# A change to a kernel

A Trainium2 kernel in Tile. Each change is traced through the code before it is run; then its result is given, and at the end why.

## The inputs

The reference program's inputs, by name, type and shape:

~~~text
L0_attn_x: float32 [8, 512, 128]
L0_attn_w_qkv: float32 [384, 128]
L0_attn_w_out: float32 [128, 128]
L0_ffn_ln1_g: float32 [128]
L0_ffn_ln1_b: float32 [128]
L0_ffn_ln2_g: float32 [128]
L0_ffn_ln2_b: float32 [128]
L0_ffn_w_qkv: float32 [128, 384]
L0_ffn_w_o: float32 [128, 128]
L0_ffn_w_gate: float32 [128, 8]
L0_ffn_w1: float32 [8, 128, 512]
L0_ffn_b1: float32 [8, 512]
L0_ffn_w2: float32 [8, 512, 128]
L0_ffn_b2: float32 [8, 128]
~~~

## The kernel

This version passes the check below. Lines that stand in the diff are not repeated here, as marked.

~~~python
from collections import deque
from contextlib import ExitStack
import concourse.bass as bass
import concourse.tile as tile
from concourse import mybir
from concourse.masks import make_identity
from concourse._compat import with_exitstack
F32 = mybir.dt.float32
BF16 = mybir.dt.bfloat16
AF = mybir.ActivationFunctionType
ALU = mybir.AluOpType
AX = mybir.AxisListType
PSUM = bass.MemoryType.PSUM
P = 128
# ... lines 15 to 28 stand in the diff
    tc: tile.TileContext,
    x: bass.AP,
    a_w_qkv: bass.AP,
    a_w_out: bass.AP,
    ln1_g: bass.AP,
    ln1_b: bass.AP,
    ln2_g: bass.AP,
    ln2_b: bass.AP,
    f_w_qkv: bass.AP,
    f_w_o: bass.AP,
    w_gate: bass.AP,
    w1: bass.AP,
    b1: bass.AP,
    w2: bass.AP,
    b2: bass.AP,
    out: bass.AP,
):
    nc = tc.nc
    cp = ctx.enter_context(tc.tile_pool(name="const", bufs=1))
    keep = ctx.enter_context(tc.tile_pool(name="keep", bufs=1))
# ... lines 49 to 81 stand in the diff
    for e in range(E):
        nc.gpsimd.memset(rev[:, :, e], float(E - e))
    NV = E * NF + 4
    rows = cp.tile([NV, P], F32, name="rows")
    nc.scalar.dma_start(rows[0 : E * NF, :], b1.rearrange("e (c p) -> (e c) p", p=P))
    for i, v in enumerate((ln1_g, ln1_b, ln2_g, ln2_b)):
        nc.scalar.dma_start(rows[E * NF + i : E * NF + i + 1, :], v.rearrange("(o p) -> o p", o=1))
    pr = small("prow")
    nc.tensor.transpose(pr[:, 0:NV], rows, ident[0:NV, 0:NV])
    cols = cp.tile([P, NV], F32, name="cols")
    nc.vector.tensor_copy(cols, pr[:, 0:NV])
    b1_sb = cols[:, 0 : E * NF].rearrange("p (e c) -> p e c", c=NF)
    lnp = cols[:, E * NF : NV]
    wg_sb = cp.tile([P, E], F32, name="wg_sb")
# ... lines 96 to 135 stand in the diff
            nc.vector.bn_aggr(mv[:, t, :], st[:, t, :])
        nc.gpsimd.tensor_scalar(rstd, mv[:, :, 1], EPS, None, ALU.add)
        nc.gpsimd.tensor_tensor(rstd, rstd, nhalf, ALU.pow)
        for t in range(NT):
            eng.tensor_scalar(
# ... lines 141 to 200 stand in the diff
                    py[:, t * P : (t + 1) * P], oT[:, t * P : (t + 1) * P], wo[L],
                    start=True, stop=True,
                )
# ... lines 204 to 234 stand in the diff
            for t in range(NT):
                nc.tensor.matmul(
                    pl[:, t * E : (t + 1) * E], xfT[:, b, t * P : (t + 1) * P], wg_sb,
                    start=True, stop=True,
                )
            lg, pr, mx, sm = g("lg"), g("pr"), g("gmx", 1), g("gsm", 1)
            nc.vector.tensor_copy(lg.rearrange("p t e -> p (t e)"), pl[:, 0 : NT * E])
# ... lines 242 to 248 stand in the diff
            cur, tops, hits = pr, [], []
            for k in range(2):
                m, hit, key = g(f"m{k}", 1), g(f"hit{k}"), g(f"key{k}", 1)
                nc.vector.tensor_reduce(out=m, in_=cur, axis=AX.X, op=ALU.max)
                nc.vector.tensor_tensor(hit, cur, bc(m), ALU.is_equal)
                nc.vector.tensor_tensor(hit, hit, rev, ALU.mult)
                nc.vector.tensor_reduce(out=key, in_=hit, axis=AX.X, op=ALU.max)
                nc.vector.tensor_tensor(hit, hit, bc(key), ALU.is_equal)
                tops.append(m)
                hits.append(hit)
                if k == 0:
                    cur = g("rest")
                    nc.vector.scalar_tensor_tensor(cur, hit, -2.0, pr, ALU.mult, ALU.add)
            nc.vector.tensor_tensor(tops[0], tops[0], tops[1], ALU.add)
            nc.vector.reciprocal(tops[0], tops[0])
# ... lines 264 to 519 stand in the diff
            gb = mp.tile([P, E * S], F32, tag="gb", name=f"gb{b}")
            nc.sync.dma_start(
                gb, gates_d[b].rearrange("e s -> (e s)").partition_broadcast(P)
            )
            return gT, gb
        def hidden(b, e):
            hT = mp.tile([P, NF, S], F32, tag="hT", name=f"hT{b}_{e}", bufs=3)
            for c2 in range(NF // 2):
                t = big(f"h{b}_{e}_{c2}")
                for j in range(2):
                    c = 2 * c2 + j
                    nc.tensor.matmul(
                        t[:, j, :], w1_sb[:, e, c * P : (c + 1) * P], xfT[:, b, :],
                        start=True, stop=True,
                    )
                for j in range(2):
                    c = 2 * c2 + j
                    nc.scalar.activation(
                        hT[:, c, :], t[:, j, :], AF.Gelu_apprx_tanh, bias=b1_sb[:, e, c : c + 1], scale=1.0
                    )
            return hT
        gates = {0: load_gates(0)}
        hTs = {(0, 0): hidden(0, 0)}
        acc = None
        for b in range(B):
            if b + 1 < B:
                gates[b + 1] = load_gates(b + 1)
            gT, gb = gates.pop(b)
            acc = mp.tile([P, S], F32, tag="acc", name=f"acc{b}")
            pb = small(f"pb{b}")
            nc.tensor.matmul(pb, b2_sb, gT, start=True, stop=True)
            nc.scalar.copy(acc, pb)
            for e in range(E):
                nxt = (b, e + 1) if e + 1 < E else (b + 1, 0)
                if nxt[0] < B:
                    hTs[nxt] = hidden(*nxt)
                hT = hTs.pop((b, e))
                py = small(f"pe{b}_{e}")
                for c in range(NF):
                    nc.tensor.matmul(
                        py, w2_sb[:, e, c, :], hT[:, c, :], start=(c == 0), stop=(c == NF - 1)
                    )
                tmp = mp.tile([P, S], F32, tag="tmp", name=f"tmp{b}_{e}")
                nc.vector.tensor_tensor(tmp, py, gb[:, e * S : (e + 1) * S], ALU.mult)
                nc.gpsimd.tensor_tensor(acc, acc, tmp, ALU.add)
            pt = small(f"pf{b}")
            for t in range(NT):
                nc.tensor.transpose(pt[:, t * P : (t + 1) * P], acc[:, t * P : (t + 1) * P], ident)
            r = mp.tile([P, NT, D], F32, tag="rf", name=f"rf{b}")
            nc.vector.tensor_tensor(
                r.rearrange("p t d -> p (t d)"), pt, xsum[:, b].rearrange("p t d -> p (t d)"), ALU.add
            )
            y = mp.tile([P, NT, D], F32, tag="y", name=f"y{b}")
            layer_norm(mp, r, y, f"f{b}", nc.vector)
            nc.sync.dma_start(out[b].rearrange("(t p) d -> p t d", p=P), y)
_INS = [
    'L0_attn_x', 'L0_attn_w_qkv', 'L0_attn_w_out', 'L0_ffn_ln1_g', 'L0_ffn_ln1_b',
    'L0_ffn_ln2_g', 'L0_ffn_ln2_b', 'L0_ffn_w_qkv', 'L0_ffn_w_o', 'L0_ffn_w_gate',
    'L0_ffn_w1', 'L0_ffn_b1', 'L0_ffn_w2', 'L0_ffn_b2',
]
_OUTS = [((8, 512, 128), 'float32')]
def kernel(**inputs):
    import numpy as _np
    import concourse.bacc as _bacc
    import concourse.tile as _tile
    from concourse import mybir as _mybir
    from concourse.bass_utils import run_bass_kernel_spmd as _run
    nc = _bacc.Bacc("TRN2", target_bir_lowering=False, num_devices=1)
    arrays, args = {}, []
    for name in _INS:
        a = _np.ascontiguousarray(inputs[name])
        arrays[f"in_{name}_dram"] = a
        args.append(nc.dram_tensor(f"in_{name}_dram", a.shape, _mybir.dt.from_np(a.dtype), kind="ExternalInput").ap())
    for i, (shape, dtype) in enumerate(_OUTS):
        dt = _mybir.dt.from_np(_np.dtype(dtype))
        args.append(nc.dram_tensor(f"out_{i}_dram", shape, dt, kind="ExternalOutput").ap())
    with _tile.TileContext(nc) as tc:
        attn_moe_kernel(tc, *args)
    r = _run(nc, [arrays], core_ids=[0])
    got = tuple(r.results[0][f"out_{i}_dram"] for i in range(len(_OUTS)))
    return got[0]
~~~

## The check

Each version is built for the chip and then run in the instruction-level simulator with its race detector on. The run must end, and the outputs must be finite and agree with the reference within bounds. A version can fail by a data race, a semaphore race, a deadlock, NaN or inf, wrong values, a read of memory that it has not written, or a refusal by the build. The simulator fills memory that was never written with NaN and refuses most reads of bytes that still belong to an earlier tile. Tile gives a tile its slot at its first write; tiles of one tag take their slots in the order in which the code first writes them, while other ready work may be reordered; a deadlock over slots is found when the kernel is built.

## Change 1, to the kernel above

~~~diff
--- before.py
+++ after.py
@@ -15,14 +15,14 @@
 B, S, D = 8, 512, 128
 NT = S // P
 H, HD = 16, 8
-HG = 4
-NG = H // HG
+R = 4
 HP = 32
 E, F = 8, 512
 NF = F // P
 EPS = 1e-5
 NEG = -1e30
 SCALE = HD ** -0.5
+LAG = 16
 @with_exitstack
 def attn_moe_kernel(
     ctx: ExitStack,
@@ -49,33 +49,49 @@
     ps = ctx.enter_context(tc.tile_pool(name="ps", bufs=2, space=PSUM))
     dram = ctx.enter_context(tc.tile_pool(name="dram", bufs=1, space=bass.MemoryType.DRAM))
     def big(name):
-        return ps.tile([P, 2, 512], F32, tag="big", name=name, bufs=3)
+        return ps.tile([P, 2, 512], F32, tag="big", name=name, bufs=2)
     def small(name):
-        return ps.tile([P, 512], F32, tag="small", name=name, bufs=2)
+        return ps.tile([P, 512], F32, tag="small", name=name, bufs=4)
     ident = cp.tile([P, P], F32, name="ident")
     make_identity(nc, ident)
-    ident_b = cp.tile([P, P], BF16, name="ident_b")
-    nc.vector.tensor_copy(ident_b, ident)
-    mask_f = cp.tile([P, 2, 2, P], F32, name="mask_f")
-    nc.gpsimd.memset(mask_f, 0.0)
-    nc.gpsimd.affine_select(
-        out=mask_f[:, :, 0, :], in_=mask_f[:, :, 0, :], compare_op=ALU.is_ge, fill=NEG,
-        base=0, pattern=[[0, 2], [1, P]], channel_multiplier=-1,
+    masks = cp.tile([P, 2, 4, P], BF16, name="masks")
+    eye = cp.tile([P, 2, HP], BF16, name="eye")
+    with tc.tile_pool(name="mload", bufs=1) as ml:
+        mask_f = ml.tile([P, 2, 4, P], F32, name="mask_f")
+        eye_f = ml.tile([P, 2, HP], F32, name="eye_f")
+        nc.gpsimd.memset(mask_f, 0.0)
+        nc.gpsimd.memset(eye_f, 0.0)
+        for r in range(R):
+            g = slice(HP * r, HP * (r + 1))
+            nc.gpsimd.affine_select(
+                out=mask_f[g, 0], in_=mask_f[g, 0], compare_op=ALU.is_ge, fill=NEG,
+                base=0, pattern=[[-HP, 4], [1, P]], channel_multiplier=-1,
+            )
+            nc.gpsimd.affine_select(
+                out=mask_f[g, 1], in_=mask_f[g, 1], compare_op=ALU.is_ge, fill=NEG,
+                base=0, pattern=[[HP, 4], [-1, P]], channel_multiplier=1,
+            )
+            nc.gpsimd.affine_select(
+                out=eye_f[g], in_=eye_f[g], compare_op=ALU.not_equal, fill=1.0,
+                base=0, pattern=[[0, 2], [-1, HP]], channel_multiplier=1,
+            )
+        nc.vector.tensor_copy(
+            masks.rearrange("p a c m -> p (a c m)"), mask_f.rearrange("p a c m -> p (a c m)")
+        )
+        nc.vector.tensor_copy(eye.rearrange("p a i -> p (a i)"), eye_f.rearrange("p a i -> p (a i)"))
+    GT, LT = 0, 1
+    kmask = cp.tile([P, 4], F32, name="kmask")
+    nc.vector.tensor_reduce(
+        out=kmask, in_=ident.rearrange("p (r v d) -> p v r d", r=R, v=4), axis=AX.XY, op=ALU.add
     )
-    nc.gpsimd.affine_select(
-        out=mask_f[:, :, 1, :], in_=mask_f[:, :, 1, :], compare_op=ALU.is_ge, fill=NEG,
-        base=0, pattern=[[0, 2], [-1, P]], channel_multiplier=1,
+    augp = cp.tile([P, 4], F32, name="augp")
+    nc.vector.tensor_reduce(
+        out=augp, in_=ident.rearrange("p (r w d) -> p d w r", r=R, w=4)[:, 0], axis=AX.X, op=ALU.add
     )
-    mask = cp.tile([P, 4 * P], BF16, name="mask")
-    nc.vector.tensor_copy(mask, mask_f.rearrange("p a b k -> p (a b k)"))
-    aug4 = cp.tile([P, HG], F32, name="aug4")
-    nc.gpsimd.memset(aug4, 0.0)
-    nc.gpsimd.affine_select(
-        out=aug4, in_=aug4, compare_op=ALU.not_equal, fill=-1.0,
-        base=-HD, pattern=[[-HP, HG]], channel_multiplier=1,
-    )
-    aug = cp.tile([P, 1], F32, name="aug")
-    nc.vector.tensor_reduce(out=aug, in_=aug4, axis=AX.X, op=ALU.add)
+    aug = cp.tile([P, 4], F32, name="aug")
+    nc.vector.tensor_scalar(aug, augp, -1.0, None, ALU.mult)
+    def aug_of(v):
+        return (v + 2) % 4
     nhalf = cp.tile([P, NT], F32, name="nhalf")
     nc.gpsimd.memset(nhalf, -0.5)
     rev = cp.tile([P, NT, E], F32, name="rev")
@@ -96,40 +112,27 @@
     nc.scalar.dma_start(wg_sb, w_gate)
     b2_sb = cp.tile([E, D], F32, name="b2_sb")
     nc.scalar.dma_start(b2_sb, b2)
-    wq, wk, wv, wo = [], [], [], []
-    for L in range(2):
-        for lst, nm in ((wq, "wq"), (wk, "wk")):
-            t = cp.tile([P, H, HP], F32, name=f"{nm}{L}")
-            nc.gpsimd.memset(t, 0.0)
-            lst.append(t)
-        wv.append(cp.tile([P, D], F32, name=f"wv{L}"))
-        wo.append(cp.tile([P, D], F32, name=f"wo{L}"))
+    w_in = [cp.tile([P, 3, D], F32, name=f"w_in{L}") for L in range(2)]
+    wo = [cp.tile([P, D], F32, name=f"wo{L}") for L in range(2)]
     with tc.tile_pool(name="wload", bufs=1) as wl:
         w0 = wl.tile([P, 4, D], F32, name="w0")
         nc.sync.dma_start(w0[:, 0:3, :], a_w_qkv.rearrange("(c p) d -> p c d", p=P))
         nc.sync.dma_start(w0[:, 3, :], a_w_out)
-        w3 = wl.tile([P, 3, D], F32, name="w3")
-        nc.scalar.dma_start(w3, f_w_qkv.rearrange("d (c o) -> d c o", c=3))
+        nc.scalar.dma_start(w_in[1], f_w_qkv.rearrange("d (c o) -> d c o", c=3))
         nc.scalar.dma_start(wo[1], f_w_o)
         pw = small("pw")
         for c in range(4):
             nc.tensor.transpose(pw[:, c * P : (c + 1) * P], w0[:, c, :], ident)
-        nc.vector.tensor_copy(wq[0][:, :, 0:HD], pw[:, 0:P].rearrange("p (h d) -> p h d", h=H))
-        nc.vector.tensor_copy(wk[0][:, :, 0:HD], pw[:, P : 2 * P].rearrange("p (h d) -> p h d", h=H))
-        nc.scalar.copy(wv[0], pw[:, 2 * P : 3 * P])
+        nc.vector.tensor_copy(w_in[0].rearrange("p c o -> p (c o)"), pw[:, 0 : 3 * P])
         nc.scalar.copy(wo[0], pw[:, 3 * P : 4 * P])
-        nc.vector.tensor_copy(wq[1][:, :, 0:HD], w3[:, 0, :].rearrange("p (h d) -> p h d", h=H))
-        nc.vector.tensor_copy(wk[1][:, :, 0:HD], w3[:, 1, :].rearrange("p (h d) -> p h d", h=H))
-        nc.vector.tensor_copy(wv[1], w3[:, 2, :])
-    w1_sb = keep.tile([P, E, F], F32, name="w1_sb")
-    w2_sb = keep.tile([P, E, NF, D], F32, name="w2_sb")
     xsum = keep.tile([P, B, NT, D], F32, name="xsum")
     xfT = keep.tile([P, B, S], F32, name="xfT")
+    w1_sb = keep.tile([P, E, F], F32, name="w1_sb")
     gates_d = dram.tile([B, E, S], F32, name="gates_d")
     def layer_norm(pool, src, dst, name, eng):
-        st = pool.tile([P, NT, 6], F32, tag="st", name=f"st_{name}")
-        mv = pool.tile([P, NT, 2], F32, tag="mv", name=f"mv_{name}")
-        rstd = pool.tile([P, NT], F32, tag="rstd", name=f"rstd_{name}")
+        st = pool.tile([P, NT, 6], F32, tag="st", name=f"st_{name}", bufs=2)
+        mv = pool.tile([P, NT, 2], F32, tag="mv", name=f"mv_{name}", bufs=2)
+        rstd = pool.tile([P, NT], F32, tag="rstd", name=f"rstd_{name}", bufs=2)
         for t in range(NT):
             nc.vector.bn_stats(st[:, t, :], src[:, t, :])
         for t in range(NT):
@@ -141,60 +144,74 @@
                 dst[:, t, :], src[:, t, :], mv[:, t, 0:1], rstd[:, t : t + 1],
                 ALU.subtract, ALU.mult,
             )
-    with tc.tile_pool(name="att", bufs=2) as ap:
+    with tc.tile_pool(name="att", bufs=2) as ap, tc.manual_schedule(
+        engines={mybir.EngineType.PE}
+    ):
         vbuf = []
         for i in range(2):
-            t = ap.tile([P, NT, H, HP], F32, name=f"vbuf{i}", bufs=1)
+            t = ap.tile([P, NT, R, 4, HP], F32, name=f"vbuf{i}", bufs=1)
             nc.gpsimd.memset(t, 0.0)
-            nc.gpsimd.memset(t[:, :, :, HD : HD + 1], 1.0)
+            for v in range(4):
+                c = 16 + v % 2
+                nc.gpsimd.memset(t[:, :, :, v, c : c + 1], 1.0)
             vbuf.append(t)
-        mxbuf = []
-        for i in range(3):
-            t = ap.tile([P, NT, P], F32, name=f"mxbuf{i}", bufs=1)
-            nc.gpsimd.memset(t, 0.0)
-            mxbuf.append(t)
-        xin, x1, actT, osb = {}, {}, {}, {}
+        mxbuf = {}
+        for vp in range(2):
+            for i in range(2):
+                t = ap.tile([P, NT, P], F32, name=f"mxbuf{vp}_{i}", bufs=1)
+                nc.gpsimd.memset(t, 0.0)
+                mxbuf[vp, i] = t
+        xin, x1, actT, osb, qc, kv = {}, {}, {}, {}, {}, {}
         def load_x(b):
             xin[b] = ap.tile([P, NT, D], F32, tag="xin", name=f"xin{b}", bufs=3)
             nc.sync.dma_start(xin[b], x[b].rearrange("(t p) d -> p t d", p=P))
-        load_x(0)
-        load_x(1)
-        def pre(L, b, vi):
-            a = ap.tile([P, S], F32, tag="actT", name=f"actT{L}_{b}", bufs=4)
-            actT[L, b] = a
+        def pre(L, b, n):
             if L == 0:
                 src = xin[b]
             else:
                 src = ap.tile([P, NT, D], F32, tag="xh", name=f"xh{b}")
                 layer_norm(ap, x1[b], src, f"a{b}", nc.gpsimd)
-                yield
+                yield 5
             pt = small(f"pt{L}_{b}")
             for t in range(NT):
                 nc.tensor.transpose(pt[:, t * P : (t + 1) * P], src[:, t, :], ident)
+            a = ap.tile([P, S], F32, tag="actT", name=f"actT{L}_{b}")
             if L == 0:
                 nc.scalar.copy(a, pt)
             else:
                 nc.scalar.activation(a, pt, AF.Identity, bias=lnp[:, 1:2], scale=lnp[:, 0:1])
-            yield
+            yield 2
+            pq, pk = small(f"pq{L}_{b}"), small(f"pk{L}_{b}")
+            nc.tensor.matmul(pq, w_in[L][:, 0, :], a, start=True, stop=True)
+            nc.tensor.matmul(pk, w_in[L][:, 1, :], a, start=True, stop=True)
+            q = ap.tile([P, S], F32, tag="qc", name=f"qc{L}_{b}", bufs=3)
+            k = ap.tile([P, 4, S], F32, tag="kv", name=f"kv{L}_{b}", bufs=3)
+            nc.scalar.copy(q, pq)
+            for v in range(4):
+                w = aug_of(v)
+                nc.scalar.activation(
+                    k[:, v, :], pk, AF.Identity, bias=aug[:, w : w + 1], scale=kmask[:, v : v + 1]
+                )
+            qc[L, b], kv[L, b], actT[L, b] = q, k, a
+        def values(L, b, n):
             pv = small(f"pvp{L}_{b}")
             for t in range(NT):
                 nc.tensor.matmul(
-                    pv[:, t * P : (t + 1) * P], a[:, t * P : (t + 1) * P], wv[L],
+                    pv[:, t * P : (t + 1) * P], actT[L, b][:, t * P : (t + 1) * P], w_in[L][:, 2, :],
                     start=True, stop=True,
                 )
-            nc.vector.tensor_copy(
-                vbuf[vi].rearrange("p t h c -> p (t h) c")[:, :, 0:HD],
-                pv.rearrange("p (u d) -> p u d", d=HD),
-            )
-            osb[L, b] = ap.tile([P, NT, D], F32, tag="osb", name=f"osb{L}_{b}", bufs=3)
-            yield
+            vd = vbuf[n % 2].rearrange("p t r v c -> p (t r) v c")
+            vs = pv.rearrange("p (u i w d) -> p u i w d", i=2, w=2, d=HD)
+            for w in range(2):
+                nc.vector.tensor_copy(vd[:, :, w::2, HD * w : HD * (w + 1)], vs[:, :, :, w, :])
+            osb[L, b] = ap.tile([P, NT, D], F32, tag="osb", name=f"osb{L}_{b}")
         def project(L, b, resid, dst):
             po = small(f"po{L}_{b}")
             for t in range(NT):
                 nc.tensor.transpose(po[:, t * P : (t + 1) * P], osb[L, b][:, t, :], ident)
-            oT = ap.tile([P, S], F32, tag="oT", name=f"oT{L}_{b}")
+            oT = ap.tile([P, S], F32, tag="oh", name=f"oT{L}_{b}", bufs=3)
             nc.scalar.copy(oT, po)
-            yield
+            yield 2
             py = small(f"py{L}_{b}")
             for t in range(NT):
                 nc.tensor.matmul(
@@ -204,31 +221,29 @@
             nc.vector.tensor_tensor(
                 dst.rearrange("p t d -> p (t d)"), py, resid.rearrange("p t d -> p (t d)"), ALU.add
             )
-            yield
         def post0(b):
-            r = ap.tile([P, NT, D], F32, tag="r", name=f"r0_{b}")
+            r = ap.tile([P, NT, D], F32, tag="r", name=f"r0_{b}", bufs=1)
             yield from project(0, b, xin[b], r)
-            x1[b] = ap.tile([P, NT, D], F32, tag="x1", name=f"x1_{b}", bufs=3)
+            x1[b] = ap.tile([P, NT, D], F32, tag="x1", name=f"x1_{b}", bufs=4)
             layer_norm(ap, r, x1[b], f"o{b}", nc.gpsimd)
-            yield
         def post1(b):
-            r = ap.tile([P, NT, D], F32, tag="r", name=f"r1_{b}")
+            r = ap.tile([P, NT, D], F32, tag="r", name=f"r1_{b}", bufs=1)
             yield from project(1, b, x1[b], r)
             nc.gpsimd.tensor_tensor(xsum[:, b], x1[b], r, ALU.add)
             xh = ap.tile([P, NT, D], F32, tag="xh", name=f"xm{b}")
             layer_norm(ap, r, xh, f"m{b}", nc.gpsimd)
-            yield
+            yield 6
             pt = small(f"ptm{b}")
             for t in range(NT):
                 nc.tensor.transpose(pt[:, t * P : (t + 1) * P], xh[:, t, :], ident)
             nc.scalar.activation(
                 xfT[:, b, :], pt, AF.Identity, bias=lnp[:, 3:4], scale=lnp[:, 2:3]
             )
-            yield
+            yield 2
             yield from gating(b)
         def gating(b):
             def g(nm, w=E):
-                return ap.tile([P, NT, w], F32, tag=nm, name=f"{nm}{b}")
+                return ap.tile([P, NT, w], F32, tag=nm, name=f"{nm}{b}", bufs=1)
             def bc(t):
                 return t.to_broadcast([P, NT, E])
             pl = small(f"pl{b}")
@@ -242,7 +257,7 @@
             nc.vector.tensor_reduce(out=mx, in_=lg, axis=AX.X, op=ALU.max)
             nc.vector.tensor_tensor(lg, lg, bc(mx), ALU.subtract)
             nc.scalar.activation(pr, lg, AF.Exp)
-            yield
+            yield 2
             nc.vector.tensor_reduce(out=sm, in_=pr, axis=AX.X, op=ALU.add)
             nc.vector.reciprocal(sm, sm)
             nc.vector.tensor_tensor(pr, pr, bc(sm), ALU.mult)
@@ -264,256 +279,223 @@
             nc.vector.tensor_tensor(hits[0], hits[0], hits[1], ALU.add)
             nc.vector.tensor_tensor(pr, pr, hits[0], ALU.mult)
             nc.vector.tensor_tensor(pr, pr, bc(tops[0]), ALU.mult)
-            yield
+            yield 6
             pg = small(f"pg{b}")
             for t in range(NT):
-                nc.tensor.matmul(
-                    pg[0:E, t * P : (t + 1) * P], pr[:, t, :], ident, start=True, stop=True
-                )
+                nc.tensor.transpose(pg[0:E, t * P : (t + 1) * P], pr[:, t, :], ident)
             gT = ap.tile([E, S], F32, tag="gT", name=f"gT{b}")
             nc.vector.tensor_copy(gT, pg[0:E, :])
             nc.sync.dma_start(gates_d[b], gT)
-            yield
-        class Unit:
-            def __init__(self, n, L, b, g, vi):
-                self.L, self.b, self.g, self.v = L, b, g, vbuf[vi]
-                self.name = f"{L}_{b}_{g}"
-                self.mx = mxbuf[n % 3]
-                self.pt = []
-            def qk(self):
-                L, a = self.L, actT[self.L, self.b]
-                t = big(f"qk{self.name}")
-                for i, w in enumerate((wq[L], wk[L])):
-                    nc.tensor.matmul(
-                        t[:, i, :], w[:, self.g * HG : (self.g + 1) * HG, :].rearrange("p h c -> p (h c)"),
-                        a, start=True, stop=True,
+        def a_tiles(L):
+            if L == 0:
+                return [
+                    ([(0, 0, 0, P), (1, P, 0, 2 * P)], [(GT, 0, 2, 2 * P), (LT, P, 1, 0)],
+                     [(0, 1, 0, P), (1, 1, P, 2 * P)]),
+                    ([(2, 0, P, 2 * P), (3, 2 * P, 2 * P, 2 * P)],
+                     [(GT, P, 2, 2 * P), (LT, 0, 2, 2 * P)], [(2, 2, 0, 2 * P)]),
+                ]
+            return [
+                ([(0, 0, 0, P), (1, P, 0, 2 * P)], [(GT, 0, 2, 2 * P)],
+                 [(0, 1, 0, P), (1, 1, P, 2 * P)]),
+                ([(2, 0, 0, 3 * P)], [(GT, 2 * P, 1, 0)], [(2, 1, 0, 3 * P)]),
+                ([(3, 0, 0, 4 * P)], [(GT, 3 * P, 1, 0)], [(3, 1, 0, 4 * P)]),
+            ]
+        def b_tiles(L):
+            if L == 0:
+                return [
+                    ([(0, 0, 0, 2 * P), (1, 2 * P, P, 2 * P)],
+                     [(LT, 0, 2, 2 * P), (GT, P, 2, 2 * P)]),
+                    ([(2, 0, 2 * P, 2 * P), (3, 2 * P, 3 * P, P)],
+                     [(LT, 0, 2, 2 * P), (GT, P, 1, 0)]),
+                ]
+            return [
+                ([(0, 0, 0, 4 * P)], [(LT, 0, 1, 0)]),
+                ([(1, 0, P, 3 * P)], [(LT, 0, 1, 0)]),
+                ([(2, 0, 2 * P, 2 * P), (3, 2 * P, 3 * P, P)], [(LT, 0, 2, 2 * P)]),
+            ]
+        def scores(dst, r, lhs, rhs, parts, masked):
+            g = slice(HP * r, HP * (r + 1))
+            ops = []
+            for n, (blk, c0, o0, w) in enumerate(parts):
+                ops.append(lambda blk=blk, c0=c0, o0=o0, w=w, n=n: nc.tensor.matmul(
+                    dst[:, c0 : c0 + w], lhs[g, blk * P : (blk + 1) * P], rhs[g, o0 : o0 + w],
+                    start=(n == 0), stop=False,
+                ))
+            for m, (kind, c0, n, step) in enumerate(masked):
+                for c in range(4):
+                    s0 = c0 + HP * c
+                    if n == 1:
+                        o, e = dst[:, s0 : s0 + HP], eye[g, 0, :]
+                    else:
+                        o = dst.rearrange("p (n w) -> p n w", w=step)[:, 0:2, s0 : s0 + HP]
+                        e = eye[g]
+                    ops.append(lambda o=o, e=e, c=c, kind=kind, last=(
+                        m == len(masked) - 1 and c == 3
+                    ): nc.tensor.matmul(
+                        o, masks[g, kind, c, :], e, start=False, stop=last,
+                    ))
+            return ops
+        class Pair:
+            def __init__(self, n, L, b, vp):
+                self.L, self.b, self.vp = L, b, vp
+                self.name = f"{L}_{b}_{vp}"
+                self.vb = vbuf[n % 2]
+                self.mx = mxbuf[vp, n % 2]
+                self.pt = {}
+                nA = len(a_tiles(L))
+                self.steps = [(vv, i, pr) for vv in range(2) for i in range(nA) for pr in range(2)]
+            def a_ops(self, k):
+                vv, i, pr = self.steps[k]
+                v = 2 * self.vp + vv
+                parts, masked, reds = a_tiles(self.L)[i]
+                t = big(f"sa{self.name}_{k}")
+                ops = [
+                    scores(t[:, j, :], 2 * pr + j, qc[self.L, self.b],
+                           kv[self.L, self.b][:, v, :], parts, masked)
+                    for j in range(2)
+                ]
+                def after():
+                    c = 8 * aug_of(v)
+                    m = self.mx.rearrange("p q (r c) -> p r q c", c=HP)[:, 2 * pr : 2 * pr + 2, :, c]
+                    for q0, nq, c0, w in reds:
+                        nc.vector.tensor_reduce(
+                            out=m[:, :, q0 : q0 + nq],
+                            in_=t[:, :, c0 : c0 + w] if nq == 1
+                            else t.rearrange("p j (q k) -> p j q k", q=nq),
+                            axis=AX.X, op=ALU.max,
+                        )
+                return ops, after
+            def b_ops(self, k):
+                vv, i, pr = self.steps[k]
+                pr = 1 - pr
+                v = 2 * self.vp + vv
+                parts, masked = b_tiles(self.L)[i]
+                w = parts[-1][1] + parts[-1][3]
+                if (vv, i) not in self.pt:
+                    self.pt[vv, i] = ap.tile(
+                        [P, R, w], F32, tag=f"p{i}_{w}", name=f"p{self.name}_{vv}_{i}",
+                        bufs=3 if i < 2 else 2
                     )
-                self.qT = ap.tile([P, S], F32, tag="qT", name=f"qT{self.name}", bufs=3)
-                self.kT = ap.tile([P, S], F32, tag="kT", name=f"kT{self.name}", bufs=3)
-                nc.scalar.copy(self.qT, t[:, 0, :])
-                nc.scalar.activation(self.kT, t[:, 1, :], AF.Identity, bias=aug, scale=1.0)
-            def a_steps(self):
-                if self.L == 0:
-                    return [(self.a_win, (i, pr)) for i in range(2) for pr in range(2)]
-                return [(self.a_causal, (q, pr)) for q in ((0, 1), (2,), (3,)) for pr in range(2)]
-            def mx_out(self, pr, q0, nq):
-                v = self.mx[:, q0 : q0 + nq, :].rearrange("p q (h c) -> p h q c", c=HP)
-                return v[:, 2 * pr : 2 * pr + 2, :, HD]
-            def a_win(self, half, pr):
-                t = big(f"sa{self.name}_{half}_{pr}")
-                off = P if half == 0 else 0
-                w = 4 * P - off
-                for j in range(2):
-                    nc.tensor.matmul(t[:, j, 0:w], ident_b, mask[:, off:], start=True, stop=False)
-                for i in range(2):
-                    qb = 2 * half + i
-                    k0 = max(0, qb - 1) * P
-                    k1 = (qb + 1) * P
-                    c0 = max(0, i * 2 * P - off)
+                pt = self.pt[vv, i]
+                ts = [small(f"sb{self.name}_{k}_{j}") for j in range(2)]
+                ops = [
+                    scores(ts[j], 2 * pr + j, kv[self.L, self.b][:, v, :], self.qm, parts, masked)
+                    for j in range(2)
+                ]
+                def after():
                     for j in range(2):
-                        r = slice(HP * (2 * pr + j), HP * (2 * pr + j + 1))
-                        nc.tensor.matmul(
-                            t[:, j, c0 : c0 + k1 - k0],
-                            self.qT[r, qb * P : (qb + 1) * P], self.kT[r, k0:k1],
-                            start=False, stop=(i == 1),
+                        nc.scalar.activation(
+                            pt[:, 2 * pr + j, :], ts[j][:, 0:w], AF.Exp, scale=SCALE
                         )
-                if half == 0:
-                    nc.vector.tensor_reduce(
-                        out=self.mx_out(pr, 0, 1), in_=t[:, :, 0:P], axis=AX.X, op=ALU.max
-                    )
-                    nc.vector.tensor_reduce(
-                        out=self.mx_out(pr, 1, 1), in_=t[:, :, P : 3 * P], axis=AX.X, op=ALU.max
-                    )
-                else:
-                    nc.vector.tensor_reduce(
-                        out=self.mx_out(pr, 2, 2),
-                        in_=t.rearrange("p j (q k) -> p j q k", q=2), axis=AX.X, op=ALU.max,
-                    )
-            def a_causal(self, qbs, pr):
-                t = big(f"sa{self.name}_{qbs[0]}_{pr}")
-                c0 = 0
-                for qb in qbs:
-                    w = (qb + 1) * P
-                    for j in range(2):
-                        r = slice(HP * (2 * pr + j), HP * (2 * pr + j + 1))
-                        nc.tensor.matmul(
-                            t[:, j, c0 : c0 + w],
-                            self.qT[r, qb * P : (qb + 1) * P], self.kT[r, 0:w],
-                            start=True, stop=False,
-                        )
-                    for j in range(2):
-                        nc.tensor.matmul(
-                            t[:, j, c0 + w - P : c0 + w], ident_b, mask[:, P : 2 * P],
-                            start=False, stop=True,
-                        )
-                    c0 += w
-                c0 = 0
-                for qb in qbs:
-                    w = (qb + 1) * P
-                    nc.vector.tensor_reduce(
-                        out=self.mx_out(pr, qb, 1), in_=t[:, :, c0 : c0 + w], axis=AX.X, op=ALU.max
-                    )
-                    c0 += w
+                return ops, after
             def b_prep(self):
                 pm = small(f"pm{self.name}")
                 for q in range(NT):
                     nc.tensor.transpose(pm[:, q * P : (q + 1) * P], self.mx[:, q, :], ident)
                 self.qm = ap.tile([P, S], F32, tag="qm", name=f"qm{self.name}")
-                nc.vector.tensor_tensor(self.qm, pm, self.qT, ALU.add)
-            def key_tiles(self):
-                if self.L == 0:
-                    return [
-                        [(0, 0, 0, 2 * P), (1, 2 * P, P, 2 * P)],
-                        [(2, 0, 2 * P, 2 * P), (3, 2 * P, 3 * P, P)],
-                    ]
-                return [
-                    [(0, 0, 0, 4 * P)],
-                    [(1, 0, P, 3 * P)],
-                    [(2, 0, 2 * P, 2 * P), (3, 2 * P, 3 * P, P)],
-                ]
-            def b_steps(self):
-                return [(self.b_tile, (i, pr)) for i in range(len(self.key_tiles())) for pr in range(2)]
-            def b_tile(self, i, pr):
-                blocks = self.key_tiles()[i]
-                w = blocks[-1][1] + blocks[-1][3]
-                if pr == 0:
-                    self.pt.append(
-                        ap.tile([P, HG, w], F32, tag=f"p{i}_{w}", name=f"p{self.name}_{i}",
-                                bufs=2)
-                    )
-                pt = self.pt[i]
-                t = big(f"sb{self.name}_{i}_{pr}")
-                win = self.L == 0
-                if win:
-                    for j in range(2):
-                        nc.tensor.matmul(t[:, j, 0:w], ident_b, mask[:, 0:w], start=True, stop=False)
-                for kb, c0, q0, n in blocks:
-                    for j in range(2):
-                        r = slice(HP * (2 * pr + j), HP * (2 * pr + j + 1))
-                        nc.tensor.matmul(
-                            t[:, j, c0 : c0 + n],
-                            self.kT[r, kb * P : (kb + 1) * P], self.qm[r, q0 : q0 + n],
-                            start=not win, stop=win and kb == blocks[-1][0],
-                        )
-                    for j in range(0 if win else 2):
-                        nc.tensor.matmul(
-                            t[:, j, c0 : c0 + P], ident_b, mask[:, 0:P], start=False, stop=True
-                        )
-                nc.scalar.activation(pt[:, 2 * pr : 2 * pr + 2, :], t[:, :, 0:w], AF.Exp, scale=SCALE)
-            def c(self):
-                po = small(f"pc{self.name}")
-                where = {}
-                for i, blocks in enumerate(self.key_tiles()):
-                    for kb, c0, q0, n in blocks:
-                        where[kb] = (i, c0, q0, n)
-                def mm(kb, q0, n, start, stop):
-                    i, c0, f0, _ = where[kb]
-                    for j in range(HG):
-                        nc.tensor.matmul(
-                            po[HP * j : HP * (j + 1), q0 : q0 + n],
-                            self.v[:, kb, self.g * HG + j, :],
-                            self.pt[i][:, j, c0 + q0 - f0 : c0 + q0 - f0 + n],
-                            start=start, stop=stop,
-                        )
-                if self.L == 0:
-                    mm(0, 0, P, True, True)
-                    for qb in range(1, NT):
-                        mm(qb - 1, qb * P, P, True, False)
-                        mm(qb, qb * P, P, False, True)
-                else:
-                    for kb in range(NT):
-                        mm(kb, kb * P, S - kb * P, kb == 0, kb == NT - 1)
-                self.oT = ap.tile([P, S], F32, tag="oh", name=f"oh{self.name}")
-                nc.scalar.copy(self.oT, po)
-                self.pt = None
+                nc.vector.tensor_tensor(self.qm, pm, qc[self.L, self.b], ALU.add)
+            def c(self, vv):
+                v = 2 * self.vp + vv
+                if vv == 0:
+                    self.po = small(f"pc{self.name}")
+                for i, (parts, _) in enumerate(b_tiles(self.L)):
+                    for n, (kb, c0, q0, w) in enumerate(parts):
+                        first = vv == 0 and i == 0 and n == 0
+                        last = vv == 1 and kb == NT - 1
+                        split = self.L == 0 and vv == 0 and kb > 0 and w > P
+                        for o in (0, P) if split else (0,):
+                            m = P if split else w
+                            for r in range(R):
+                                nc.tensor.matmul(
+                                    self.po[HP * r : HP * (r + 1), q0 + o : q0 + o + m],
+                                    self.vb[:, kb, r, v, :],
+                                    self.pt[vv, i][:, r, c0 + o : c0 + o + m],
+                                    start=first, stop=last,
+                                )
+                if vv == 1:
+                    self.oT = ap.tile([P, S], F32, tag="oh", name=f"oh{self.name}", bufs=3)
+                    nc.scalar.copy(self.oT, self.po)
+                    self.pt = None
             def d(self):
                 tr = small(f"tr{self.name}")
                 for q in range(NT):
                     nc.tensor.transpose(
                         tr[:, q * P : (q + 1) * P], self.oT[:, q * P : (q + 1) * P], ident
                     )
-                v = tr.rearrange("p (u c) -> p u c", c=HP)
-                rs = ap.tile([P, NT * HG, 1], F32, tag="rs", name=f"rs{self.name}")
-                nc.vector.reciprocal(rs, v[:, :, HD : HD + 1])
-                o = osb[self.L, self.b][:, :, self.g * HG * HD : (self.g + 1) * HG * HD]
+                u = tr.rearrange("p (u c) -> p u c", c=HP)
+                rs = ap.tile([P, NT * R, 2, 1], F32, tag="rs", name=f"rs{self.name}")
+                nc.vector.reciprocal(rs[:, :, :, 0], u[:, :, 16:18])
+                o = osb[self.L, self.b].rearrange("p q (r v d) -> p (q r) v d", r=R, v=4)
                 nc.vector.tensor_tensor(
-                    o.rearrange("p q (h d) -> p q h d", d=HD),
-                    tr.rearrange("p (q h c) -> p q h c", q=NT, c=HP)[:, :, :, 0:HD],
-                    rs.rearrange("p (q h) o -> p q h o", h=HG).to_broadcast([P, NT, HG, HD]),
-                    ALU.mult,
+                    o[:, :, 2 * self.vp : 2 * self.vp + 2, :],
+                    u[:, :, 0:16].rearrange("p u (v d) -> p u v d", v=2),
+                    rs.to_broadcast([P, NT * R, 2, HD]), ALU.mult,
                 )
-        sets = [s for i in range(B + 1) for s in ((0, i), (1, i - 1)) if 0 <= s[1] < B]
-        units = [
-            Unit(n * NG + g, L, b, g, n % 2) for n, (L, b) in enumerate(sets) for g in range(NG)
-        ]
-        bg = deque()
-        done = set()
-        def job(key, gen):
-            yield from gen
-            done.add(key)
-        def step():
-            while bg:
+        sets = [(0, 0), (0, 1)]
+        for b in range(B):
+            if b + 2 < B:
+                sets.append((0, b + 2))
+            sets.append((1, b))
+        pairs, events = [], {}
+        def at(t, f):
+            events.setdefault(t, []).append(f)
+        def run(gen):
+            def go(t):
                 try:
-                    next(bg[0])
-                    return
+                    at(t + next(gen), go)
                 except StopIteration:
-                    bg.popleft()
-        def need(key):
-            while key not in done:
-                step()
-        bg.append(job(("pre", sets[0]), pre(*sets[0], 0)))
-        need(("pre", sets[0]))
-        units[0].qk()
-        n_units = len(units)
-        for i in range(n_units + 2):
-            ua = units[i] if i < n_units else None
-            ub = units[i - 1] if 0 <= i - 1 < n_units else None
-            uc = units[i - 2] if 0 <= i - 2 < n_units else None
-            if ua is not None and ua.g == 0:
-                n = i // NG
-                if n < len(sets) and sets[n][0] == 0 and sets[n][1] + 2 < B:
-                    load_x(sets[n][1] + 2)
-                if n in (0, 1):
-                    if n == 0:
-                        nc.sync.dma_start(w1_sb, w1.rearrange("e d f -> d e f"))
-                    else:
-                        nc.sync.dma_start(w2_sb, w2.rearrange("e (c p) d -> p e c d", p=P))
-            if ua is not None and ua.g == 2 and i // NG + 1 < len(sets):
-                n = i // NG + 1
-                bg.append(job(("pre", sets[n]), pre(*sets[n], n % 2)))
-            a = deque(ua.a_steps()) if ua is not None else deque()
-            bb = deque(ub.b_steps()) if ub is not None else deque()
-            if a:
-                f, args = a.popleft()
-                f(*args)
-            if ub is not None:
-                ub.b_prep()
-            k = 0
-            while a or bb:
-                if bb:
-                    f, args = bb.popleft()
-                    f(*args)
-                if a:
-                    f, args = a.popleft()
-                    f(*args)
-                if k == 1 and uc is not None:
-                    uc.c()
-                if k >= 1:
-                    step()
-                k += 1
-            if i + 1 < n_units:
-                nu = units[i + 1]
-                need(("pre", (nu.L, nu.b)))
-                nu.qk()
-            if uc is not None:
-                if k <= 1:
-                    uc.c()
-                uc.d()
-                if uc.g == NG - 1:
-                    bg.append(job(("post", (uc.L, uc.b)), (post0, post1)[uc.L](uc.b)))
-        while bg:
-            step()
+                    pass
+            return go
+        atiles, t = [], 0
+        for n, (L, b) in enumerate(sets):
+            n_tiles = len(a_tiles(L)) * 4
+            if n > 0:
+                at(max(t - (9 if (L, b) == (1, 0) else 13), 0), run(pre(L, b, n)))
+            if L == 0 and n > 0:
+                at(max(t - 40, 0), lambda _, b=b: load_x(b))
+            at(t + 3, lambda _, n=n, L=L, b=b: values(L, b, n))
+            for vp in range(2):
+                p = Pair(n, L, b, vp)
+                pairs.append(p)
+                atiles += [(p, k) for k in range(n_tiles)]
+                t += n_tiles
+                at(t + 1, lambda _, p=p: p.b_prep())
+                at(t + LAG, lambda _, p=p: p.c(0))
+                at(t + LAG + 1, lambda _, p=p: p.c(1))
+                at(t + LAG + 2, lambda _, p=p: p.d())
+                if vp == 1:
+                    at(t + LAG + 4, run((post0, post1)[L](b)))
+        at(20, lambda _: nc.sync.dma_start(w1_sb, w1.rearrange("e d f -> d e f")))
+        load_x(0)
+        for _ in pre(*sets[0], 0):
+            pass
+        T = len(atiles)
+        t = 0
+        while t < T + LAG or any(k >= t for k in events):
+            for f in events.pop(t, []):
+                f(t)
+            lists, afters = [], []
+            if t < T:
+                p, k = atiles[t]
+                o, f = p.a_ops(k)
+                lists += o
+                afters.append(f)
+            if 0 <= t - LAG < T:
+                p, k = atiles[t - LAG]
+                o, f = p.b_ops(k)
+                lists += o
+                afters.append(f)
+            lists = [deque(o) for o in lists]
+            while any(lists):
+                for o in lists:
+                    if o:
+                        o.popleft()()
+            for f in afters:
+                f()
+            t += 1
     with tc.tile_pool(name="moe", bufs=2) as mp:
+        w2_sb = mp.tile([P, E, NF, D], F32, name="w2_sb", bufs=1)
+        nc.sync.dma_start(w2_sb, w2.rearrange("e (c p) d -> p e c d", p=P))
         def load_gates(b):
             gT = mp.tile([E, S], F32, tag="gTl", name=f"gTl{b}")
             nc.sync.dma_start(gT, gates_d[b])
~~~

### Trace

1. Hunks in order.
- Constants: `R = 4`, `LAG = 16`.
- PSUM tags: `big` 2 slots of 2 banks, `small` 4 slots of 1 bank. New constants `masks`, `eye`, `kmask`, `aug`.
- Weights: unpadded `w_in`; `w2_sb` leaves `keep`.
- `layer_norm` tiles get `bufs=2`.
- `att` pool: manual PE schedule, new `vbuf`/`mxbuf`, `pre` makes `qc`, `kv`; new `values`.
- `project`, `post0`, `post1`, `gating`: buffer counts, `oT` joins tag `oh`, `pg` by transpose.
- `scores`, `Pair`, event loop replace `Unit`.
- `moe`: `w2_sb` loaded there.

2. PSUM space: 2×2 + 4×1 = 8 banks, exactly the 8 available.

3. SBUF per partition, attention phase. `keep`: 3×16384 = 49152. `const`: ident 512, masks 2048, eye 128, w_in 3072, wo 1024, rows 512, b2 512, small tiles about 500, near 8400. `att`: vbuf 2×8192 = 16384; mxbuf 8192; xin 6144; xh 4096; actT 4096; qc 6144; kv 24576; osb 4096; oh 6144; r 2048; x1 8192; qm 4096; gT 4096; `p0_512` 24576; `p1_384` 18432; `p2_384` 12288; rs, st and gating tiles about 1500. Sum 155100. Total about 212650 bytes, against about 212992 usable (208 KiB). The margin is a few hundred bytes and padding of the small tiles could consume it. A space refusal stays possible.

4. Head layout. Head h = 4r+v sits on partitions 32r+8v..+7. `kmask[p,v]` is 1 on those rows. `augp` view is `p d w r`, `[:, 0]` picks d=0, so `augp[p,w]` is 1 at p = 32r+8w. For vp=0, `aug_of` gives 2, 3: maxima go to columns 16, 24 of each group, and `k[:, v]` holds −1 on that row and zero on the other foreign rows. `qm = pm + qc` there holds max + q_other, so the shift is −(max + q_other) per query. In the A pass the score already includes −q_other, so max = true max − q_other, and the B shift is exactly −true max. Rows of heads 0, 1 in `qm` are clean, since `mxbuf[vp, i]` is only ever written at that pair's columns.

5. Masks. Kind 0 keeps m − 32c − i ≥ 0, if the channel index is relative to the slice start. The mask matmul gives out[m, 32c+i] = masks[i,c,m], so column ≤ row is kept: causal for the A pass. Kind 1 keeps column ≥ row, causal for the B pass. Whether the channel index is slice-relative the Trainium skill does not say. For L=0 tile 1: LT at 0 and 256, GT at 128 and 384, matching q2 against keys 128..383 and q3 against 256..511.

6. Written-bits in `scores`. `start=(n == 0)` clears the bank on all four quadrants; part 1 overwrites cleared columns; masks accumulate. The Trainium skill, PSUM — Partial Sum Buffer, states this idiom works for disjoint columns. Each `t[:, j]` and `ts[j]` bank is written by one row tile r only, so no two row tiles share a bank.

7. `c(vv)`. For vv=0, L=0, kb0 with `start=True` per quadrant writes 0..255. kb1 splits: 128..255 accumulates, 256..383 overwrites. kb2 likewise; kb3 accumulates. vv=1 accumulates all; its V sits in columns 8..15 with ones at 17, zero elsewhere. `d` reads sums at 16:18. Consistent.

8. `load_x` timing. Set n=1 starts at t=16: `pre` at 3, `load_x(1)` at 0. Set 2 (0,2) starts at 32: load at 0, three `xin` slots filled. Set 3 (1,0) starts at 48, ends 72. Set 4 (0,3): load at 32, needing xin0 released; its last reader is `post0(0)`, starting at 16+20 = 36, add at 38. The DMA waits on the sync queue, which only that queue's later DMAs follow; no cycle arises from it.

9. Is `x1[0]` ready for `pre(1,0)` at 48−9 = 39? `post0(0)` runs the second stage at 38 and sets `x1[0]` there. Yes. For (1,1): sets (0,3) 72..88, (1,1) starts 88, pre at 75; `post0(1)` at 52, done at 54.

10. `small` slots under fixed PE order. Within a tick, tiles taken by events (`pm`, `pt`, `pq`, `pk`, `tr`, `py`) are released by ACT or DVE reads issued at once. `self.po` is held from tick t+16 to t+17, across one B step taking two slots: 3 of 4, plus short-lived ones that free themselves. No cycle.

11. Order of `c` against B steps. A pair's tiles have indices t−n..t−1; the last B step runs at t−1+16, before `c(0)` at t+16. `b_prep` at t+1 must precede the first B step at t−n+16: n=8 gives t+8, n=12 gives t+4. Both hold.

12. `qm` slots, 2: pair p's `qm` written at t+1, last read t+15. Pair p+2 writes at t+17 with n=8. Closes.

13. `p` tags. Each pair allocates `p0_512` twice (vv=0,1), both released only at `c(0)`, `c(1)` at t+16, t+17. The next pair's first B step is at tick t+16, after `c(0)` events: two live plus one is within 3. `p2_384`, 2 slots, L=1: vv0, vv1 held; the next pair's i=2 comes at t+20, after release. Closes.

14. `vbuf[n % 2]`. `values(n)` at start+3 overwrites the buffer of set n−2. Set 0 ends at 16; its pair 1 runs `c(0)`, `c(1)` at 32, 33; `values` of set 2 at 35. With a 16-long middle set: c(1) at end+17, values at end+16+3 = end+19. Closes.

15. `mxbuf[vp, n%2]`: read at t+1, rewritten a set later. `osb`, 2 slots: the tile gets its slot at first write, `d` of pair 0. osb0 first written at 26, last read at 36; osb1 at 42; osb2 at 58. Closes.

16. `kv`, `qc`, 3 slots. kv0 is read until 31. kv3, from `pre` at 39+7 = 46, is free. Generally kv(n+3) is written near start(n+3)−11, and kv(n) ends at start(n+1)+15; two sets between give at least 32−11 = 21. `actT`, 2 slots: a(n) read at start+3, a(n+2) written later. Closes.

17. `x1`, 4 slots: x1[b] lives to `post1(b)`. post1(0) at 92..94; x1[3] written at 110, x1[4] at 150. Closes. `xin`: load(4) at 112−40 = 72 needs xin1, freed at 54. `r`, one slot: each is written and fully read in one tick. `xh`: xm held six ticks, pre's five, at most two live. `oh`: three slots, short lives.

18. Bank `pw` is read by `nc.vector.tensor_copy` and `nc.scalar.copy`; Tile serializes two engines on one tile's bank. The `pg` transpose has fp32 input [128,8] and output [8,128] with a 128-wide identity, a legal shape.

19. Weighing. No certain fault was found. The open risks are the SBUF margin, the strided mask output spanning written and cleared columns, and the channel index. The strided mask `[:, 0:2, s0:s0+HP]` touches only columns already written by the parts, since the parts precede it in `ops`; that closes the riskiest access. The forecast is a pass.

Verdict before the run: it passes the check (chance of passing: 57 in 100).

### Result

The version passed the check. It also gave the right result on a Trainium2 chip.

## Why change 1 passed

A near version deadlocked:

~~~text
DeadlockException: Deadlock detected!
Tile xin2_230 (needed by I-231, InstDMACopy from kernel.py::168) is waiting for a slot of tag 'xin' of pool 'att' (bufs=2); all of that tag's slots are held by xin0_200, xin1_228.
If the tiles on a line above must be live at the same time, raise bufs= for their tag or give some of them another tag.
  line 573, in kernel: with _tile.TileContext(nc) as tc:
~~~

From that version to this one (the hunks that bear on the fault; 9 others are left out):

~~~diff
--- before.py
+++ after.py
@@ -165,5 +164,5 @@
         xin, x1, actT, osb, qc, kv = {}, {}, {}, {}, {}, {}
         def load_x(b):
-            xin[b] = ap.tile([P, NT, D], F32, tag="xin", name=f"xin{b}")
+            xin[b] = ap.tile([P, NT, D], F32, tag="xin", name=f"xin{b}", bufs=3)
             nc.sync.dma_start(xin[b], x[b].rearrange("(t p) d -> p t d", p=P))
         def pre(L, b, n):
~~~

The tightest place is the `xin` tag. Layer-0 sets take 16 ticks, so sets 1 and 2 start at 16 and 32, and `at(max(t - 40, 0), ...)` puts `load_x(1)` and `load_x(2)` at tick 0, beside `load_x(0)`. `xin[0]` is the residual in `project(0, b, xin[b], r)` and is last read by the add at tick 38 (16 + 16 + 4 + 2).

The rule comes from the message: tiles of one tag that must be live together need that many slots. With `bufs=2`, `xin2_230` waited on slots held by `xin0_200` and `xin1_228`. The message does not name the rest of the cycle. It likely runs through PE, whose order `tc.manual_schedule` appears to fix. The transposes of `pre(0, 2)` at tick 19 (32 − 13) need `xin[2]`. They stand ahead of the `py` matmuls at tick 38, which the freeing add needs. That deadlock was found at build, so no program reached a chip.

`bufs=3` in `load_x` gives all three tiles a slot. `load_x(3)` at tick 32 waits for `xin[0]` until 38, and its first PE reader comes at tick 59 (72 − 13), so no cycle forms. `load_x(4)` at 72 finds `xin[1]` freed at 54. Changing that line alone was not run.

The trace in hindsight. Step 8 decided it by counting three `xin` slots at tick 0 and the release at 38. It closed the wait of `load_x(3)` on the sync queue alone; the closing fact is that its first PE reader comes at 59, after 38. Step 19 ranked the strided mask above this.

Step 15 is false in "rewritten a set later": `mxbuf[vp, n % 2]` is rewritten two sets later (read at 9, rewritten from 32).

Steps 10 to 17 rested on a guess about `tc.manual_schedule`. The result settles step 3's space doubt (212208 bytes unpadded on recount) and, with the chip run, step 5's channel index.

To carry over. When a Tile kernel fixes PE order and prefetches into a tag whose tiles are read again late, find each tile's last-read tick. Check that a load waiting for a slot has its first PE reader after the PE work that frees that slot.
